# A change to a kernel

A Trainium2 kernel in raw Bass. Each change is traced through the code before it is run; then its result is given, and at the end why.

## The inputs

The reference program's inputs, by name, type and shape:

~~~text
x: float32 [6250, 256]
src: int32 [200000]
dst: int32 [200000]
L0_gnn_W: float32 [256, 256]
L0_gnn_att_src: float32 [4, 64]
L0_gnn_att_dst: float32 [4, 64]
L0_mix_W_qkv: float32 [256, 768]
L0_mix_b_qkv: float32 [768]
L0_mix_W_out: float32 [256, 256]
L0_mix_b_out: float32 [256]
L0_ffn_Wr: float32 [256, 8]
L0_ffn_br: float32 [8]
L0_ffn_W1: float32 [8, 256, 256]
L0_ffn_b1: float32 [8, 256]
L0_ffn_g1: float32 [8, 256]
L0_ffn_be1: float32 [8, 256]
L0_ffn_m1: float32 [8, 256]
L0_ffn_v1: float32 [8, 256]
L0_ffn_W2: float32 [8, 256, 256]
L0_ffn_b2: float32 [8, 256]
L0_ffn_g2: float32 [8, 256]
L0_ffn_be2: float32 [8, 256]
L0_ffn_m2: float32 [8, 256]
L0_ffn_v2: float32 [8, 256]
L0_ffn_Wo: float32 [8, 256, 256]
L0_ffn_bo: float32 [8, 256]
~~~

## The kernel

This version passes the check below. Parts that the changes do not touch are left out, as marked.

~~~python
from contextlib import ExitStack
import numpy as np
import concourse.bass as bass
from concourse import mybir
ALU = mybir.AluOpType
ACT = mybir.ActivationFunctionType
AX = mybir.AxisListType.X
F32 = mybir.dt.float32
BF16 = mybir.dt.bfloat16
I32 = mybir.dt.int32
P = 128
N, D = 6250, 256
HEADS, HD = 4, 64
NB = -(-N // P)
NPAD = NB * P
EDGES = 200000
CH = 4
# ... lines 18 to 20 left out
SV = 8
# ... lines 22 to 27 left out
HC = HD + 1
RW = HEADS * HC
# ... lines 30 to 37 left out
ONE = 1
C_ID, C_IOTA, C_VALID, C_GLAST, C_THR, C_W = 0, P, 2 * P, 2 * P + NB, 2 * P + NB + 1, 2 * P + NB + 2
def bc(ap, axis, n):
    a = ap.unsqueeze(axis)
    shape = list(a.shape)
    shape[axis] = n
    return a.to_broadcast(shape)
# ... lines 45 to 53 left out
class Mem:
# ... lines 55 to 57 left out
    def sb(self, name, shape, dt=F32):
        return self.ctx.enter_context(self.nc.sbuf_tensor(name, shape, dt))
    def ps(self, name, shape, dt=F32):
        return self.ctx.enter_context(self.nc.psum_tensor(name, shape, dt))
# ... lines 62 to 64 left out
    def count(self, name):
# ... lines 66 to 97 left out
def edge_lists(nc, io, dr, K, W):
    with ExitStack() as ctx:
# ... lines 100 to 114 left out
        ps_row = m.ps("ps_row", [P, 512])
        ps_pen = m.ps("ps_pen", [P, 512])
        ps_base = m.ps("ps_base", [P, 512])
        ps_brk = m.ps("ps_brk", [P, 512])
        ps_t = [m.ps(f"ps_t{i}", [P, 512]) for i in range(2)]
        consts_in, first_in, copied, gathered, extra_in = map(m.sem, (
            "consts_in", "first_in", "lists_copied", "extra_gathered", "extra_stored"))
        firsts_f, first_bc, idx_ready, pen_t, rows_ready, rows_bc, base_ready = map(m.count, (
            "firsts_f", "first_bc", "idx_ready", "pen_t", "rows_ready", "rows_bc", "base_ready"))
        tile_in = m.sem("tile_in")
        dch, ones_set, cast, turned, spread = map(m.count, (
            "dve_chain_l", "ones_set_l", "tile_cast", "tile_turned", "tile_spread"))
        m.start_counts(((spread, 3),))
        with nc.Block() as block:
            @block.sync
            def _(sp):
                sp.dma_start(K.cst[:], io["cst"]).then_inc(consts_in, 16)
# ... lines 132 to 156 left out
            def _(pe):
# ... lines 158 to 161 left out
                pe.transpose(ps_pen[0:1, 0:P], cnt[:, 2:3], K.cst[:, C_ID:C_ID + P]).then_inc(pen_t, 1)
# ... lines 163 to 165 left out
                with pe.Fori(0, TT // 2) as i:
                    for q in range(2):
                        pe.wait_ge(cast, ONE + i * 8 + (4 * q + 4))
                        pe.wait_ge(spread, ONE + i * 6 + 3 * q)
                        for k in range(3):
                            pe.transpose(ps_t[q][:, k * P:(k + 1) * P], rawf[q][:, k, :],
                                         K.cst[:, C_ID:C_ID + P]).then_inc(turned, 1)
            @block.vector
            def _(dve):
# ... lines 175 to 183 left out
                link(dve.tensor_copy(K.cstb[:], K.cst[:, 0:2 * P]))
                dve.wait_ge(first_bc, ONE + 1)
                link(dve.tensor_scalar(below[:], ps_row[:, 0:NG], K.cst[:, C_THR:C_THR + 1], None, ALU.is_lt))
                link(dve.tensor_reduce(cnt[:, 0:1], below[:], AX, ALU.add))
                link(dve.tensor_scalar(cnt[:, 1:2], cnt[:, 0:1], -1.0, 0.0, ALU.add, ALU.max))
                link(dve.tensor_scalar(cnt[:, 2:3], cnt[:, 0:1], 0.0, -1.0e6, ALU.is_equal, ALU.mult))
                dve.tensor_copy(gidx[:], cnt[:, 1:2]).then_inc(idx_ready, 1)
                dve.wait_ge(pen_t, ONE + 1)
                link(dve.tensor_scalar(base[:], blkf[:], float(P), None, ALU.mult))
                link(dve.tensor_tensor(base[0:1, NG:NG + NX], base[0:1, NG:NG + NX], ps_pen[0:1, 1:1 + NX], ALU.add))
                link(dve.memset(brk[:], 0.0))
                link(dve.tensor_tensor(brk[0:1, 1:NVT], blkf[0:1, 1:NVT], blkf[0:1, 0:NVT - 1], ALU.is_equal))
                link(dve.memset(brk[0:1, 0:NVT:SV], 0.0))
                link(dve.tensor_scalar(brk[:], brk[:], -1.0, BIG, ALU.add, ALU.mult))
# ... lines 198 to 200 left out
                link(dve.scalar_tensor_tensor(pk, b4[:, :, 3:4], 64.0, b4[:, :, 2:3], ALU.mult, ALU.add))
                link(dve.scalar_tensor_tensor(pk, pk, 64.0, b4[:, :, 1:2], ALU.mult, ALU.add))
                link(dve.scalar_tensor_tensor(K.blk[:].unsqueeze(2), pk, 64.0, b4[:, :, 0:1], ALU.mult, ALU.add))
                dve.wait_ge(rows_bc, ONE + 2)
                dve.tensor_copy(base_bc[:], ps_base[:, 0:NVT]).then_inc(base_ready, 1)
                dve.tensor_copy(K.brk[:], bc(ps_brk[:, 0:NVT].rearrange("p (s v) -> p s v", v=SV), 2, HEADS))\
# ... lines 207 to 209 left out
                def casts(q, i, k):
# ... lines 211 to 215 left out
                    dve.tensor_tensor(rawf[q][:, 2, P - 1:P], rawf[q][:, 2, P - 1:P], K.cst[:, C_GLAST:C_GLAST + 1],
                                      ALU.max).then_inc(cast, 1)
                def spreads(q, i):
                    dve.wait_ge(turned, ONE + i * 6 + (3 * q + 3))
                    at = bass.ds(i * (2 * P) + q * P, P)
                    dve.tensor_tensor(K.rel[:, at].rearrange("p (v j) -> p v j", j=CH),
                                      ps_t[q][:, 0:P].rearrange("p (v j) -> p v j", j=CH),
                                      bc(base_bc[:, bass.ds(i * (2 * P // CH) + q * (P // CH), P // CH)], 2, CH),
                                      ALU.subtract).then_inc(spread, 1)
                    dve.tensor_copy(K.ix[:, at], ps_t[q][:, P:2 * P]).then_inc(spread, 1)
                    dve.tensor_copy(K.last[:, at], ps_t[q][:, 2 * P:3 * P]).then_inc(spread, 1)
# ... lines 227 to 234 left out
def weights(nc, K, W):
    with ExitStack() as ctx:
# ... lines 237 to 243 left out
        ps = [m.ps(f"ps_w{i}", [P, 512]) for i in range(5)]
        bq_ready, bq_turned, dch, turned, wvt_ready, wvo, bvw, bvr_ready, var_ready, std_ready = map(m.count, (
# ... lines 246 to 248 left out
        with nc.Block() as block:
# ... lines 250 to 254 left out
            def _(pe):
                pe.wait_ge(w_in, len(W.loads) * 16)
                for ch in range(2):
                    for kh in range(2):
                        pe.transpose(ps[ch][:, kh * P:(kh + 1) * P],
                                     wqkv[:, kh, 2 * D + ch * P:2 * D + (ch + 1) * P],
                                     K.cst[:, C_ID:C_ID + P]).then_inc(turned, 1)
                pe.wait_ge(wvt_ready, ONE + 2)
                for mh in range(2):
                    for ch in range(2):
                        pe.matmul(ps[2][:, mh * D:(mh + 1) * D], wvt[:, ch, mh, :], wout[:, ch, :],
                                  start=(ch == 0), stop=(ch == 1)).then_inc(wvo, 1)
                pe.wait_ge(bvr_ready, ONE + 1)
                for ch in range(2):
                    pe.matmul(ps[3][:, 0:D], bvr[:, ch, :], wout[:, ch, :],
                              start=(ch == 0), stop=(ch == 1)).then_inc(bvw, 1)
                pe.wait_ge(bq_ready, ONE + 1)
                for kh in range(2):
                    pe.transpose(ps[4][:, kh * P:(kh + 1) * P], K.bq[:, kh * P:(kh + 1) * P],
                                 K.cst[:, C_ID:C_ID + P]).then_inc(bq_turned, 1)
            @block.vector
            def _(dve):
                link = chain(dve, dch)
                dve.wait_ge(w_in, len(W.loads) * 16)
                for kh in range(2):
                    for a in range(2):
                        link(dve.tensor_tensor(prod[:, a, :], K.wcat[:, kh, 0:D], att[:, a, :], ALU.mult))
# ... lines 282 to 287 left out
                link(dve.tensor_scalar(mean[:], mean[:], 1.0 / D, None, ALU.mult))
# ... lines 289 to 295 left out
                dve.tensor_copy(bvr[:], bc(bvc[:], 2, P)).then_inc(bvr_ready, 1)
# ... lines 297 to 300 left out
                link(dve.tensor_tensor(K.bns[:], bnp[:, 2:4, :], std[:], ALU.mult))
                link(dve.tensor_tensor(bnp[:, 0:2, :], bnp[:, 0:2, :], bnp[:, 6:8, :], ALU.subtract))
                link(dve.tensor_tensor(bnp[:, 0:2, :], bnp[:, 0:2, :], K.bns[:], ALU.mult))
                link(dve.tensor_tensor(K.bnb[:], bnp[:, 0:2, :], bnp[:, 4:6, :], ALU.add))
                dve.wait_ge(turned, ONE + 4)
                for ch in range(2):
                    dve.tensor_copy(wvt[:, ch, :, :], ps[ch][:, 0:D].rearrange("p (a b) -> p a b", b=P)).then_inc(wvt_ready, 1)
                dve.wait_ge(wvo, ONE + 4)
                link(dve.tensor_copy(K.wvo[:], ps[2][:].rearrange("p (a b) -> p a b", b=D)))
                dve.wait_ge(bvw, ONE + 2)
                link(dve.tensor_copy(K.bvw[:], ps[3][:, 0:D]))
                link(dve.tensor_tensor(K.cb[:], K.bvw[:], bout[:], ALU.add))
                dve.wait_ge(bq_turned, ONE + 2)
                link(dve.tensor_copy(K.bqc[:], ps[4][:, 0:2 * P:P]))
def project(nc, io, dr, K):
    with ExitStack() as ctx:
# ... lines 317 to 333 left out
        ps_t = [m.ps(f"ps_xt{i}", [P, 512]) for i in range(2)]
        ps_p = [m.ps(f"ps_p{i}", [P, 512]) for i in range(2)]
        ps_k = [m.ps(f"ps_k{i}", [P, 512]) for i in range(2)]
        ps_a = m.ps("ps_a", [P, 512])
        ps_s = m.ps("ps_s", [P, 512])
        settled = m.count("settled_p")
        pad_stored = m.sem("pad_stored")
        x_in, xnt_stored, rows_stored = ([m.sem(f"{n}{q}") for q in range(2)] for n in ("x_in", "xnt_stored", "rows_stored"))
        (set_, stats_d, aggr_d, var_d, std_d, rstd_d, xn_d, turned, xnt_d, proj_d, k_d, rows_d, kb_d, k2_d,
         r1_d, r2_d, r3_d, kn_d, kk_d, sums_d, init_d, fin, dch, end_sq, end_mm, added, col_d, col_mm) = map(m.count, (
# ... lines 344 to 358 left out
        with nc.Block() as block:
# ... lines 360 to 401 left out
            def _(pe):
                pe.wait_ge(set_, ONE + 4)
                pe.matmul(ps_a[:, :], zeros[:, 0:P], zeros[:, :], start=True, stop=False, skip_group_check=True)
                def front(q, t, u):
                    for j in range(IB):
                        pe.wait_ge(xn_d, ONE + t(IB) + (j + 1))
                        pe.wait_ge(xnt_d, ONE + t(IB) + max(j - 1, 0))
                        for kh in range(2):
                            mm = pe.transpose(ps_t[j % 2][:, kh * P:(kh + 1) * P], xn7[q][:, j, kh * P:(kh + 1) * P],
                                              K.cst[:, C_ID:C_ID + P])
# ... lines 412 to 445 left out
            def _(act):
# ... lines 447 to 449 left out
                def back(q, t, u, ahead):
                    for j in range(IB):
# ... lines 452 to 457 left out
                        act.copy(rows7[q][:, j, 0:RW].rearrange("p (h c) -> p h c", c=HC)[:, :, 0:HD],
# ... lines 459 to 473 left out
            def _(dve):
# ... lines 475 to 489 left out
                def norm(q, t, u):
# ... lines 491 to 493 left out
                    for j in range(IB):
                        dve.tensor_scalar(xn7[q][:, j, :], x7[q][:, j, :], mv[:, j, 0:1], var[:, 1, j:j + 1],
                                          ALU.subtract, ALU.mult).then_inc(xn_d, 1)
                def turn(q, t, u):
                    dve.wait_ge(xnt_stored[q], u(16) + 16)
                    for j in range(IB):
                        dve.wait_ge(turned, ONE + t(IB) + (j + 1))
                        dve.tensor_copy(xnt7[q][:, j, :, :].rearrange("p k n -> p (k n)"), ps_t[j % 2][:, 0:2 * P]).then_inc(xnt_d, 1)
# ... lines 502 to 507 left out
                def back(q, t, u, ahead):
# ... lines 509 to 523 left out
                    dve.tensor_tensor(ks7[:, 1, :], ks7[:, 2, :], K.cst[:, bass.ds(t(IB) + C_VALID, IB)], ALU.mult).then_inc(r3_d, 1)
                    dve.wait_ge(r3_d, ONE + t(1) + 1)
                    for j in range(IB):
                        dve.tensor_scalar(k7[:, j, :], k7[:, j, :], ks7[:, 1, j:j + 1], None, ALU.mult).then_inc(kn_d, 1)
                    if ahead:
                        norm(*ahead)
                    dve.wait_ge(rows_d, ONE + t(IB) + IB)
                    settle(dve, settled)
                    at = bass.ds(t(IB), IB)
                    dve.tensor_copy(K.acc[:, at, :], rows7[q][:, :, 0:RW]).then_inc(init_d, 1)
                    dve.tensor_copy(K.state[:, at, :], rows7[q][:, :, RW:RW + 2 * HEADS]).then_inc(init_d, 1)
                    if ahead:
                        turn(*ahead)
                pipeline(dve, front, back)
                link = chain(dve, dch)
                dve.wait_ge(added, ONE + 2 * NI + 2)
                for k, a in enumerate((k_acc, kk_acc)):
                    dve.tensor_reduce(col[:, k, :], a[:].rearrange("p j c -> p c j"), AX, ALU.add).then_inc(col_d, 1)
                dve.wait_ge(sums_d, ONE + NI * IB)
                dve.tensor_copy(att[:], ps_a[:].rearrange("p (a b) -> p a b", b=D)).then_inc(fin, 1)
                dve.wait_ge(col_mm, ONE + 4)
                dve.tensor_copy(ssb[:, 0:4], ps_s[:, 0:4]).then_inc(fin, 1)
                link(dve.memset(K.kvw[:, :, D:D + 1], 1.0))
                dve.wait_ge(end_sq, ONE + 1)
                link(dve.tensor_scalar(ssb[:, 6:8], ssb[:, 4:6], NORM_EPS, float(N) ** 0.5, ALU.max, ALU.mult))
                link(dve.reciprocal(ssb[:, 6:8], ssb[:, 6:8]))
                dve.wait_ge(end_mm, ONE + 4)
                for mh in range(2):
                    link(dve.scalar_tensor_tensor(K.kvw[:, mh, 0:D], K.bvw[:], ssb[:, mh:mh + 1], ps_p[mh][:, 0:D],
                                                  ALU.mult, ALU.add))
                    link(dve.tensor_scalar(K.kvw[:, mh, 0:D], K.kvw[:, mh, 0:D], ssb[:, 6 + mh:7 + mh], None, ALU.mult))
def attend(nc, dr, K):
    with ExitStack() as ctx:
        m = Mem(nc, ctx)
        xg = [m.sb(f"xg{q}", [P, SV, CH, TW]) for q in range(2)]
        idx = [m.sb(f"idx{q}", [P, SV * CH], I32) for q in range(2)]
        hot = [m.sb(f"hot{q}", [P, SV, CH, P], BF16) for q in range(2)]
        hotw = [m.sb(f"hotw{q}", [P, CH, P]) for q in range(2)]
        hot_t = m.sb("hot_t", [P, SV, CH * P], BF16)
        y = [m.sb(f"y{q}", [P, CH, RW]) for q in range(2)]
        dlist = [m.sb(f"dlist{q}", [HEADS * SV, GE], I32) for q in range(2)]
        dbig = m.sb("dbig", [HEADS * SV, GE])
        step_ = m.sb("seg_step", [HEADS * SV, GE])
        asrc = m.sb("asrc", [P, CH, HEADS, SV])
        fmax = m.sb("fmax", [HEADS * SV, GE])
        tails = m.sb("tails", [P, 2, SV, CH, HEADS])
        tail = m.sb("tail", [P, SV, CH, 3 * HEADS + 1], BF16)
        pair_rest = m.sb("pair_rest", [P, 2, HEADS * SV])
        pair = m.sb("pair", [P, 3, 2 * HEADS, SV], BF16)
        st = m.sb("st", [P, 4 + 3 * HEADS * SV])
# ... lines 574 to 585 stand in the diff
        xb_in, mix_out = m.sem("xb_in"), m.sem("mix_out")
        ps_o = [m.ps(f"ps_o{i}", [P, 2 * CH * P], BF16) for i in range(2)]
        ps_y = [m.ps(f"ps_y{i}", [P, 512]) for i in range(2)]
        got = [[m.sem(f"gathered{q}_{v}") for v in range(SV)] for q in range(2)]
        settled = m.count("settled_a")
        dl_in = [m.sem(f"dlist_in{q}") for q in range(2)]
# ... lines 592 to 604 stand in the diff
            return t[:, at:at + HEADS * SV].rearrange("p (h v) -> p h v", v=SV)
        def steps(eng, body):
            with eng.Fori(0, NS // 2) as i:
                for q in range(2):
                    body(q, i, lambda k, q=q, i=i: i * (2 * k) + q * k)
            if NS % 2:
                body(0, NS // 2, lambda k: (NS - 1) * k)
        m.start_counts(((mix_out, 16), (y_d, 2 * SV), (ya_d, 2 * SV), (dbig_d, 1)))
        with nc.Block() as block:
            @block.gpsimd
            def _(pool):
                def body(q, i, n):
                    pool.wait_ge(idx_d, ONE + n(1) + 1)
                    for v in range(SV):
                        pool.wait_ge(y_d, ONE + n(SV) + (v + 1))
                        pool.wait_ge(ya_d, ONE + n(SV) + (v + 1))
                        settle(pool, settled)
                        for j in range(CH):
                            c = v * CH + j
                            pool.indirect_dma_start(
                                xg[q][:, v, j, :], None, dr["table"],
                                bass.IndirectOffsetOnAxis(ap=idx[q][:, c:c + 1], axis=0)).then_inc(got[q][v], 16)
                steps(pool, body)
            @block.sync
            def _(sp):
                def body(q, i, n):
                    sp.wait_ge(qt_d, ONE + n(1))
                    settle(sp, settled)
                    sp.dma_start(xb[:].rearrange("p k n -> p (k n)"),
                                 dr["xnt"][bass.ds(n(1), 1)].rearrange("o p c -> (o p) c")).then_inc(xb_in, 16)
                    sp.wait_ge(dbig_d, ONE + n(1))
                    for h in range(HEADS):
                        sp.dma_start(dlist[q][h * SV:(h + 1) * SV, :],
                                     dr["dst"][bass.ds(n(SV), SV), :]).then_inc(dl_in[q], 16)
                    sp.wait_ge(mixc_d, ONE + n(1) + 1)
                    settle(sp, settled)
                    sp.dma_start(dr["mix"][bass.ds(n(P), P), :], mixed[:]).then_inc(mix_out, 16)
                steps(sp, body)
                sp.wait_ge(mix_out, 16 + 16 * NS)
            @block.scalar
            def _(act):
                def body(q, i, n):
                    act.wait_ge(dl_in[q], i * (16 * HEADS) + 16 * HEADS)
                    act.wait_ge(step_d, ONE + n(2))
                    act.mul(dbig[:], dlist[q][:], BIG).then_inc(dbig_d, 1)
                    for v in range(SV):
                        act.wait_ge(got[q][v], i * (16 * CH) + 16 * CH)
                    act.wait_ge(at_d, ONE + n(CH))
                    act.copy(asrc[:], xg[q][:, :, :, RW:TW].rearrange("p v j h -> p j h v")).then_inc(as_d, 1)
                    act.wait_ge(look_d, ONE + n(1))
                    for p in range(SV // 2):
                        act.wait_ge(ho_d, ONE + n(SV // 2) + (p + 1))
                        act.copy(hot_t[:, 2 * p:2 * p + 2, :].rearrange("p v n -> p (v n)"), ps_o[p % 2][:]).then_inc(ht_d, 1)
                    act.wait_ge(qt_d, ONE + n(1) + 1)
                    act.wait_ge(mix_d, ONE + n(1))
                    act.wait_ge(mix_out, n(16) + 16)
                    for mh in range(2):
                        act.activation(q2t[:, mh, :], ps_q[:, mh * P:(mh + 1) * P], ACT.Square,
                                       bias=K.bqc[:, mh:mh + 1]).then_inc(q2_d, 1)
                    act.wait_ge(q2_d, ONE + n(2) + 2)
                    act.activation(q4t[:], q2t[:], ACT.Square).then_inc(q4_d, 1)
                    act.copy(mixed[:, D + 2:MW], ps_q[:, D:2 * D]).then_inc(vo_d, 1)
                    for v in range(2):
                        widen(v, q, n)
                    act.wait_ge(mix_d, ONE + n(1) + 1)
# ... lines 670 to 687 stand in the diff
                    act.wait_ge(py_d, ONE + n(SV) + max(v - 1, 0))
                    act.copy(hotw[v % 2][:], hot[q][:, v, :, :]).then_inc(hotw_d, 1)
                steps(act, body)
            @block.tensor
            def _(pe):
                ident = K.cst[:, C_ID:C_ID + P]
                def body(q, i, n):
                    pe.wait_ge(fmax_d, ONE + n(1))
                    pe.wait_ge(as_d, ONE + n(1) + 1)
                    for j in range(CH):
                        pe.transpose(ps_t[0:HEADS * SV, j * P:(j + 1) * P],
                                     asrc[:, j, :, :].rearrange("p h v -> p (h v)"), ident).then_inc(at_d, 1)
                    pe.wait_ge(hot_d, ONE + n(4) + 4)
                    for v in range(SV):
                        p = v // 2
                        pe.wait_ge(ht_d, ONE + n(SV // 2) + max(p - 1, 0))
                        for j in range(CH):
                            at = (v % 2 * CH + j) * P
                            mm = pe.transpose(ps_o[p % 2][:, at:at + P], hot[q][:, v, j, :], K.cstb[:, 0:P])
                        if v % 2:
                            mm.then_inc(ho_d, 1)
                    pe.wait_ge(fmax_d, ONE + n(1) + 1)
                    pe.wait_ge(tail_d, ONE + n(2))
                    settle(pe, settled)
                    for j in range(CH):
                        pe.transpose(ps_f[:, j * HEADS * SV:(j + 1) * HEADS * SV], fmax[:, j * P:(j + 1) * P],
                                     ident[0:HEADS * SV, 0:HEADS * SV]).then_inc(ft_d, 1)
                    pe.wait_ge(xb_in, n(16) + 16)
                    pe.wait_ge(mixc_d, ONE + n(1))
                    for mh in range(2):
                        for kh in range(2):
                            mm = pe.matmul(ps_q[:, mh * P:(mh + 1) * P], K.wq[:, kh, mh * P:(mh + 1) * P], xb[:, kh, :],
                                           start=(kh == 0), stop=(kh == 1))
                    for kh in range(2):
                        mm = pe.matmul(ps_q[:, D:2 * D], xb[:, kh, :], K.wvo[:, kh, :], start=(kh == 0), stop=(kh == 1))
                    mm.then_inc(qt_d, 1)
                    pe.wait_ge(tp3_d, ONE + n(1) + 1)
                    pe.wait_ge(sv_d, ONE + n(1))
                    for v in range(SV):
                        for j in range(CH):
                            mm = pe.matmul(ps_m[:, v * NM:(v + 1) * NM], hot[q][:, v, j, :], tail[:, v, j, :],
                                           start=(j == 0), stop=(j == CH - 1))
                    mm.then_inc(sm_d, 1)
                    pe.wait_ge(q4_d, ONE + n(1) + 1)
                    pe.wait_ge(vo_d, ONE + n(1) + 1)
                    for kh in range(2):
                        pe.matmul(ps_q[:, 0:D + 1], q2t[:, kh, :], K.kvw[:, kh, :], start=(kh == 0), stop=(kh == 1))
                    for kh in range(2):
                        mm = pe.matmul(ps_q[:, D + 1:D + 2], q4t[:, kh, :], K.kvw[:, kh, D:D + 1], start=(kh == 0), stop=(kh == 1))
                    mm.then_inc(mix_d, 1)
                    pe.wait_ge(ht_d, ONE + n(SV // 2) + SV // 2)
                    pe.wait_ge(pp_d, ONE + n(8) + 8)
                    pe.wait_ge(s3_d, ONE + n(1))
                    for v in range(SV):
                        for j in range(CH):
                            c = v * CH + j
                            for k in range(3):
                                mm = pe.matmul(ps_l[:, c * 8:c * 8 + 8], hot_t[:, v, j * P:(j + 1) * P], pair[:, k, :, v],
                                               start=(k == 0), stop=(k == 2))
                    mm.then_inc(look_d, 1)
                    for v in range(SV):
                        pe.wait_ge(hotw_d, ONE + n(SV) + (v + 1))
                        pe.wait_ge(y_d, ONE + n(SV) + (2 * SV + v + 1))
                        pe.wait_ge(acc_d, ONE + n(SV) + max(v - 1, 0))
                        for j in range(CH):
                            if j == YV:
                                pe.wait_ge(ya_d, ONE + n(SV) + (2 * SV + v + 1))
                            mm = pe.matmul(ps_y[v % 2][:, 0:RW], hotw[v % 2][:, j, :], y[v % 2][:, j, :],
                                           start=(j == 0), stop=(j == CH - 1))
                        mm.then_inc(py_d, 1)
                steps(pe, body)
            @block.vector
# ... lines 760 to 771 stand in the diff
                    build(part, 0, 0)
                def body(q, i, n):
                    nxt = 1 - q, n(SV * CH) + SV * CH
                    dve.wait_ge(dbig_d, ONE + n(1) + 2)
                    dve.memset(step_[:, 0:1], 0.0).then_inc(step_d, 1)
                    dve.tensor_tensor(step_[:, 1:GE], dbig[:, 0:GE - 1], dbig[:, 1:GE], ALU.subtract).then_inc(step_d, 1)
                    dve.wait_ge(step_d, ONE + n(2) + 2)
                    dve.wait_ge(at_d, ONE + n(CH) + CH)
                    dve.tensor_tensor_scan(fmax[:], step_[:], ps_t[0:flat, :], -BIG, ALU.add, ALU.max).then_inc(fmax_d, 1)
                    words = [dve.value_load(K.blk[0:1, bass.ds(n(2) + k, 1)], min_val=0, max_val=(1 << 24) - 1)
                             for k in range(2)]
                    blk = [nc.s_assert_within(dve.snap((words[v // 4] >> (6 * (v % 4))) & 63), 0, NB - 1, skip_runtime_bounds_check_because="destinations are nodes")
                           for v in range(SV)]
                    last = K.last[:, bass.ds(n(SV * CH), SV * CH)].rearrange("p (v j) -> p v j", j=CH)
                    dve.wait_ge(ft_d, ONE + n(CH) + CH)
                    dve.wait_ge(sm_d, ONE + n(1))
                    kept = ps_f[:, 0:CH * flat].rearrange("p (j h v) -> p h v j", h=HEADS, v=SV)
                    parts = [tail[:, :, :, k * HEADS:(k + 1) * HEADS] for k in range(3)]
                    dve.tensor_tensor(parts[0].rearrange("p v j h -> p h v j"), kept, bc(last, 1, HEADS), ALU.mult).then_inc(tp1_d, 1)
                    dve.tensor_tensor(tails[:, 0].rearrange("p v j h -> p h v j"), kept, bc(last, 1, HEADS), ALU.mult).then_inc(tail_d, 1)
                    dve.tensor_copy(tail[:, :, :, 3 * HEADS], last).then_inc(tail_d, 1)
                    dve.wait_ge(tp1_d, ONE + n(1) + 1)
                    dve.wait_ge(tail_d, ONE + n(2) + 2)
                    dve.tensor_tensor(tails[:, 1], tails[:, 0], parts[0], ALU.subtract).then_inc(msum_d, 1)
                    dve.wait_ge(msum_d, ONE + n(2) + 1)
                    dve.tensor_copy(parts[1], tails[:, 1]).then_inc(tp2_d, 1)
                    dve.wait_ge(tp2_d, ONE + n(1) + 1)
                    dve.tensor_tensor(parts[2], tails[:, 1], parts[1], ALU.subtract).then_inc(tp3_d, 1)
                    dve.wait_ge(saved, ONE + n(SV))
                    dve.wait_ge(look_d, ONE + n(1))
                    dve.wait_ge(hotw_d, ONE + n(SV))
                    settle(dve, settled)
                    if not isinstance(i, int):
                        dve.tensor_copy(idx[q][:], K.ix[:, bass.ds(n(SV * CH) + 2 * SV * CH, SV * CH)]).then_inc(idx_d, 1)
                    build(1, *nxt)
                    for v in range(SV):
                        dve.tensor_copy(st[:, S1:S1 + 2 * flat].rearrange("p (s v) -> p s v", v=SV)[:, :, v:v + 1],
                                        K.state[:, bass.ds(blk[v], 1), :].rearrange("p o s -> p s o")).then_inc(loaded, 1)
                    dve.wait_ge(loaded, ONE + n(SV) + SV)
                    for _ in split(1, st[:, S2:S2 + flat], n):
                        pass
                    dve.wait_ge(sm_d, ONE + n(1) + 1)
                    pm = ps_m[:, 0:SV * NM].rearrange("p (v s) -> p v s", s=NM)
                    dve.tensor_reduce(zz[:, 2, :].rearrange("p (h v) -> p h v", v=SV),
                                      pm[:, :, 0:3 * HEADS].rearrange("p v (k h) -> p h v k", h=HEADS), AX, ALU.add).then_inc(msum_d, 1)
                    dve.tensor_scalar(gone[:].unsqueeze(2), pm[:, :, NM - 1:NM], -1.0, BIG, ALU.add, ALU.mult).then_inc(gone_d, 1)
                    dve.wait_ge(gone_d, ONE + n(1) + 2)
                    dve.wait_ge(msum_d, ONE + n(2) + 2)
                    dve.tensor_tensor(sv_[:].rearrange("p (h v) -> p h v", v=SV), hv(zz[:, 2, :], 0),
                                      bc(gone[:], 1, HEADS), ALU.add).then_inc(sv_d, 1)
                    dve.wait_ge(sv_d, ONE + n(1) + 1)
                    dve.tensor_tensor(sv_[:], sv_[:], st[:, S1:S1 + flat], ALU.max).then_inc(mx_d, 1)
                    dve.wait_ge(mx_d, ONE + n(1) + 1)
                    brk = K.brk[:, bass.ds(n(1), 1), :, :].rearrange("p o h v -> p (o h v)")
                    dve.tensor_tensor_scan(st[:, SN:SN + flat], brk, sv_[:], -BIG, ALU.add, ALU.max).then_inc(run_d, 1)
                    dve.wait_ge(run_d, ONE + n(1) + 1)
                    def save(v):
                        dve.wait_ge(saved, ONE + n(SV) + v)
                        dve.tensor_scalar(K.state[:, bass.ds(blk[v], 1), 0:HEADS].rearrange("p o s -> p s o"),
                                          hv(st, SN)[:, :, v:v + 1], 1.0, None, ALU.mult).then_inc(saved, 1)
                    dve.tensor_tensor(zz[:, 1, :], st[:, SN:SN + flat], st[:, S2:S2 + flat], ALU.add).then_inc(z1_d, 1)
                    dve.tensor_tensor(zz[:, 0, :], st[:, SN - 1:SN - 1 + flat], brk, ALU.add).then_inc(old1, 1)
                    dve.wait_ge(z1_d, ONE + n(1) + 1)
                    dve.scalar_tensor_tensor(zz[:, 1, :], zz[:, 1, :], SLOPE, zz[:, 1, :], ALU.mult, ALU.max).then_inc(lk1_d, 1)
                    dve.wait_ge(old1, ONE + n(1) + 1)
                    dve.tensor_tensor(zz[:, 0, :], zz[:, 0, :], st[:, S1:S1 + flat], ALU.max).then_inc(old_d, 1)
                    dve.wait_ge(lk1_d, ONE + n(1) + 1)
                    link = split(0, zz[:, 1, :], n)
                    next(link)
                    dve.wait_ge(old_d, ONE + n(1) + 1)
                    dve.tensor_tensor(zz[:, 0, :], zz[:, 0, :], st[:, S2:S2 + flat], ALU.add).then_inc(z_d, 1)
                    next(link)
                    dve.wait_ge(z_d, ONE + n(1) + 1)
                    dve.scalar_tensor_tensor(zz[:, 0, :], zz[:, 0, :], SLOPE, zz[:, 0, :], ALU.mult, ALU.max).then_inc(lk_d, 1)
                    next(link)
                    dve.wait_ge(lk_d, ONE + n(1) + 1)
                    dve.wait_ge(fo_d, ONE + n(1))
                    dve.tensor_tensor(zz[:, 3, :], zz[:, 0, :], zz[:, 1, :], ALU.subtract).then_inc(fa_d, 1)
                    next(link)
                    for v in range(SV):
                        save(v)
                    build(2, *nxt)
                    dve.wait_ge(look_d, ONE + n(1) + 1)
# ... lines 855 to 860 stand in the diff
                    dve.wait_ge(s2_d, ONE + n(1) + 1)
                    dve.tensor_tensor(scv, scv, lk[:, :, :, 0:HEADS], ALU.subtract).then_inc(s3_d, 1)
                    dve.wait_ge(s3_d, ONE + n(1) + 1)
                    dve.tensor_scalar(sc[:], sc[:], 0.0, None, ALU.min).then_inc(s4_d, 1)
                    dve.wait_ge(w_d, ONE + n(1) + 1)
                    dve.wait_ge(fo_d, ONE + n(1) + 1)
                    for v in range(SV + 1):
                        if v < SV:
                            dve.wait_ge(py_d, ONE + n(SV) + max(v - 1, 0))
                            dve.tensor_tensor(y[v % 2][:, 0:YV].rearrange("p j (h c) -> p j h c", c=HC),
                                              xg[q][:, v, 0:YV, 0:RW].rearrange("p j (h c) -> p j h c", c=HC),
                                              bc(w[:, v * CH:v * CH + YV, :], 3, HC), ALU.mult).then_inc(y_d, 1)
                        if v == 1:
                            build(3, *nxt)
                            build(0, *nxt)
                        if v > 0:
                            scale(v - 1, blk[v - 1], n)
                            add_up(v - 1, blk[v - 1], n)
                def split(k, src, n):
                    part = [pair[:, t, k * HEADS:(k + 1) * HEADS, :].rearrange("p h v -> p (h v)") for t in range(3)]
                    rest, done = pair_rest[:, k, :], 8 if k == 0 else 4
                    yield dve.tensor_copy(part[0], src).then_inc(pp_d, 1)
                    dve.wait_ge(pp_d, ONE + n(8) + (done - 3))
                    yield dve.tensor_tensor(rest, src, part[0], ALU.subtract).then_inc(pp_d, 1)
                    dve.wait_ge(pp_d, ONE + n(8) + (done - 2))
                    yield dve.tensor_copy(part[1], rest).then_inc(pp_d, 1)
                    dve.wait_ge(pp_d, ONE + n(8) + (done - 1))
                    yield dve.tensor_tensor(part[2], rest, part[1], ALU.subtract).then_inc(pp_d, 1)
                def sums(blk):
# ... lines 890 to 896 stand in the diff
                    dve.tensor_tensor(sums(blk), sums(blk), ps_y[v % 2][:, 0:RW].rearrange("p (h c) -> p h c", c=HC), ALU.add).then_inc(acc_d, 1)
                steps(dve, body)
def experts(nc, io, dr, K):
    with ExitStack() as ctx:
        m = Mem(nc, ctx)
        w1 = m.sb("w1", [P, 2, E, D])
        w2 = m.sb("w2", [P, 2, E, D])
        wo = m.sb("wo", [P, 2, E, D])
        h1 = m.sb("h1", [P, 2, IN_])
        h2 = m.sb("h2", [P, 2, IN_])
        zt = [m.sb(f"zt{q}", [P, 2, IN_]) for q in range(2)]
        yb = [m.sb(f"yb{q}", [P, IB, D]) for q in range(2)]
        x7 = m.sb("x7e", [P, IB, D])
        q7 = m.sb("q7", [P, IB, D])
        t7 = m.sb("t7", [P, IB, MW])
        bo = m.sb("bo", [P, E, D])
        wts = [m.sb(f"wts{q}", [P, IB, E]) for q in range(2)]
        lg = m.sb("lg", [P, IB, E])
        small = m.sb("small", [P, 10, IB])
        den = m.sb("den", [P, IB, HEADS])
        stats = m.sb("stats_e", [P, IB, 6])
        mv = m.sb("mv_e", [P, IB, 2])
        ps_h = [m.ps(f"ps_h{i}", [P, 512]) for i in range(4)]
        ps_y = [m.ps(f"ps_ye{i}", [P, 512]) for i in range(2)]
        ps_n = [m.ps(f"ps_n{i}", [P, 512]) for i in range(2)]
        w_in = [m.sem(f"experts_in{e}") for e in range(E)]
        bo_in, x_in, mix_in, out_d = m.sem("bo_in"), m.sem("x_in_e"), m.sem("mix_in"), m.sem("out_stored")
        names = """node_products node_reads hidden_products hidden_done expert_products expert_added
            q_small1 q_small2 q_root q_small3 q_small4 q_small5 q_small6
            mix_scaled z_based z_const den_done gat_done z_done stats_done_e aggr_done_e var_done_e std_done_e
            rstd_done_e zn_done zt_done lg_done lg_max lg_less lg_exp lg_sum lg_rec wts_done biased settled_e stored"""
        S = {k: m.count("s_" + k) for k in names.split()}
        HALF = (IB + 1) // 2
        NPR = 2 * IB
        HB = 8
        def stages(eng, node, expert):
            for k in range(5):
                node(k, 0, lambda c: 0, None)
            def iteration(q, t, more):
                for e in range(E):
                    expert(e, q, t)
                    if more and e < 5:
                        node(e, 1 - q, lambda c: t(c) + c, t)
                    if e in (5, 6):
                        node(e, q, t, None)
# ... lines 942 to 946 left out
        with nc.Block() as block:
# ... lines 948 to 973 left out
            def _(pe):
                ident = K.cst[:, C_ID:C_ID + P]
# ... lines 976 to 1017 left out
            def _(act):
                def product(k, j, t):
                    act.wait_ge(S["node_products"], ONE + t(NPR) + ((k - 3) * IB + j + 1))
                def node(k, q, t, before):
# ... lines 1022 to 1030 left out
                    elif k == 4:
                        act.wait_ge(S["lg_less"], ONE + t(1) + 1)
                        act.activation(lg[:], lg[:], ACT.Exp).then_inc(S["lg_exp"], 1)
                def expert(e, q, t):
                    done = t(E * HB) + (e * HB)
                    for layer in range(2):
                        for half in range(2):
                            for mh in range(2):
# ... lines 1039 to 1041 left out
                                act.activation((h1, h2)[layer][:, mh, half * HN:(half + 1) * HN], ps_h[g % 4][:, 0:HN],
                                               ACT.Relu, bias=K.bnb[:, layer, c:c + 1], scale=K.bns[:, layer, c:c + 1])\
# ... lines 1044 to 1046 left out
            def _(dve):
# ... lines 1048 to 1054 left out
                def node(k, q, t, before):
                    at = bass.ds(t(IB), IB)
                    if k == 0:
# ... lines 1058 to 1061 left out
                        step("q_small3", t, dve.tensor_tensor(small[:, 5, :], small[:, 2, :], small[:, 4, :], ALU.mult))
                        step("q_small4", t, dve.tensor_scalar(small[:, 6, :], small[:, 5, :], NORM_EPS, None, ALU.max))
                        step("q_small5", t, dve.reciprocal(small[:, 7, :], small[:, 6, :]))
                        step("q_small6", t, dve.tensor_tensor(small[:, 5, :], small[:, 7, :], small[:, 4, :], ALU.mult))
                    elif k in (1, 2):
                        if k == 1:
# ... lines 1068 to 1070 left out
                            step("den_done", t, dve.reciprocal(den[:].unsqueeze(3), K.acc[:, at, :].rearrange("p j (h c) -> p j h c", c=HC)[:, :, :, HD:HC]))
                        for j in range(HALF) if k == 1 else range(HALF, IB):
                            dve.tensor_tensor(yb[q][:, j, :], t7[:, j, D + 2:MW], x7[:, j, :], ALU.add).then_inc(S["z_based"], 1)
                            dve.scalar_tensor_tensor(t7[:, j, 0:D], t7[:, j, 0:D], small[:, 5, j:j + 1], K.cb[:],
                                                     ALU.mult, ALU.add).then_inc(S["mix_scaled"], 1)
                            a = K.acc[:, bass.ds(t(IB) + j, 1), :]
                            dve.tensor_tensor(q7[:, j, :].rearrange("p (h c) -> p h c", c=HD),
                                              a.rearrange("p o (h c) -> p (o h) c", c=HC)[:, :, 0:HD],
                                              bc(den[:, j, :], 2, HD), ALU.mult).then_inc(S["gat_done"], 1)
# ... lines 1080 to 1097 left out
                    elif k == 3:
                        dve.wait_ge(S["std_done_e"], ONE + t(1) + 1)
                        step("rstd_done_e", t, dve.reciprocal(small[:, 9, :], small[:, 9, :]))
                        for j in range(IB):
                            dve.tensor_scalar(x7[:, j, :], yb[q][:, j, :], mv[:, j, 0:1], small[:, 9, j:j + 1],
                                              ALU.subtract, ALU.mult).then_inc(S["zn_done"], 1)
                    elif k == 4:
# ... lines 1105 to 1109 left out
                        dve.tensor_tensor(lg[:], lg[:], bc(small[:, 3, :], 2, E), ALU.subtract).then_inc(S["lg_less"], 1)
# ... lines 1111 to 1113 left out
                        dve.tensor_tensor(wts[q][:], lg[:], bc(small[:, 6, :], 2, E), ALU.mult).then_inc(S["wts_done"], 1)
                    elif k in (5, 6):
# ... lines 1116 to 1119 left out
                        for e in range(E // 2) if k == 5 else range(E // 2, E):
                            dve.wait_ge(S["biased"], ONE + t(E * IB) + e * IB)
                            for j in range(IB):
                                dve.scalar_tensor_tensor(yb[q][:, j, :], bo[:, e, :], wts[q][:, j, e:e + 1], yb[q][:, j, :],
                                                         ALU.mult, ALU.add).then_inc(S["biased"], 1)
                def expert(e, q, t):
# ... lines 1126 to 1131 left out
                    for j in range(IB):
                        dve.wait_ge(S["expert_products"], ONE + t(E * IB) + (e * IB + j + 1))
                        dve.scalar_tensor_tensor(yb[q][:, j, :], ps_y[j % 2][:, 0:D], wts[q][:, j, e:e + 1], yb[q][:, j, :],
                                                 ALU.mult, ALU.add).then_inc(S["expert_added"], 1)
                stages(dve, node, expert)
def graph_layer(nc, io):
    with ExitStack() as ctx:
# ... lines 1139 to 1145 left out
        class K:
            cst = m.sb("cst", [P, C_W])
            cstb = m.sb("cstb", [P, 2 * P], BF16)
# ... lines 1149 to 1155 left out
        with ExitStack() as lists:
            ml = Mem(nc, lists)
            K.rel = ml.sb("rel", [P, NVT * CH], BF16)
# ... lines 1159 to 1161 left out
            K.blk = ml.sb("blk", [1, NVT // 4], I32)
# ... lines 1163 to 1174 left out
def kernel(**inputs):
# ... lines 1176 to 1190 left out
    cst = np.zeros((P, C_W), np.float32)
    cst[:, C_ID:C_ID + P] = np.eye(P)
    cst[:, C_IOTA:C_IOTA + P] = np.arange(P)
    cst[:, C_VALID:C_VALID + NB] = np.arange(NB) * P + np.arange(P)[:, None] < N
    cst[:, C_GLAST] = np.arange(P) % CH == CH - 1
    cst[:, C_THR] = np.arange(P) * P
# ... lines 1197 to 1199 left out
    given = {
        "x": x, "src": edges(a["src"], 0), "dst": edges(a["dst"], NODST), "cst": cst, "cst_row": cst_row,
# ... lines 1202 to 1217 left out
~~~

## The check

Each version is built for the chip and then run in the instruction-level simulator with its race detector on. The run must end, and the outputs must be finite and agree with the reference within bounds. A version can fail by a data race, a semaphore race, a deadlock, NaN or inf, wrong values, a read of memory that it has not written, or a refusal by the build. The simulator fills memory that was never written with NaN and refuses most reads of bytes that still belong to an earlier tile.

## Change 1, to the kernel above

~~~diff
--- before.py
+++ after.py
@@ -574,12 +574,16 @@
         sv_ = m.sb("sv", [P, HEADS * SV])
         gone = m.sb("gone", [P, SV])
         zz = m.sb("zz", [P, 4, HEADS * SV])
-        fo = m.sb("fo", [P, HEADS * SV])
         sc = m.sb("sc", [P, SV * CH * HEADS])
-        w = m.sb("w", [P, SV * CH, HEADS])
+        w_last = m.sb("w_last", [P, SV, HEADS])
         ps_t, ps_fm, ps_l, ps_q = (m.ps(n, [P, 512]) for n in ("ps_at", "ps_fm", "ps_l", "ps_q"))
         NM = 3 * HEADS + 1
-        ps_f, ps_m = ps_fm[:, 0:CH * HEADS * SV], ps_fm[:, CH * HEADS * SV:CH * HEADS * SV + SV * NM]
+        FM = CH * HEADS * SV + SV * NM
+        ps_f, ps_m = ps_fm[:, 0:CH * HEADS * SV], ps_fm[:, CH * HEADS * SV:FM]
+        iota = ps_fm[:, FM:FM + P]
+        LK = SV * CH * 2 * HEADS
+        w = ps_l[:, LK:LK + SV * CH * HEADS].rearrange("p (c h) -> p c h", h=HEADS)
+        fo = ps_l[:, LK + SV * CH * HEADS:LK + SV * CH * HEADS + HEADS * SV]
         xb = m.sb("xb", [P, 2, P])
         q2t, q4t = m.sb("q2t", [P, 2, P]), m.sb("q4t", [P, 2, P])
         mixed = m.sb("mixed", [P, MW])
@@ -592,13 +596,13 @@
         (idx_d, hot_d, dbig_d, step_d, at_d, fmax_d, ft_d, tail_d, sm_d, loaded, gone_d, sv_d, mx_d, run_d,
          saved, old1, old_d, z_d, lk_d, fa_d, fo_d, ho_d, ht_d, look_d, s1_d, s2_d, s3_d, s4_d, w_d,
          vo_d, qt_d, q2_d, q4_d, mix_d, mixc_d, hotw_d, ya_d, msum_d, tp1_d, tp2_d, tp3_d, pp_d, z1_d, lk1_d,
-         y_d, py_d, sc_d, acc_d, as_d) = map(m.count, (
+         y_d, py_d, sc_d, acc_d, as_d, wl_d, iota_d) = map(m.count, (
             "idx_staged", "hot_built", "dst_scaled", "segments_done", "asrc_turned", "fmax_done", "fmax_turned",
             "tails_done", "max_summed", "state_loaded", "gone_done", "sv_done", "max_with_state", "running_max",
             "state_saved", "old_shifted", "old_done", "fold_z", "fold_leaky", "fold_arg", "fold_done", "hot_turned",
             "hot_t_done", "looked_up", "score_z", "score_leaky", "score_less", "score_capped",
             "weights_done", "values_copied", "q_turned", "q_squared", "q_fourth", "mix_products", "mix_copied", "hot_widened", "y_done_act", "max_joined", "tail_first", "tail_second", "tail_third",
-            "pair_parts", "max_shifted", "max_leaky", "y_done", "y_summed", "acc_scaled", "acc_done", "asrc_packed"))
+            "pair_parts", "max_shifted", "max_leaky", "y_done", "y_summed", "acc_scaled", "acc_done", "asrc_packed", "last_weights", "iota_set"))
         YV = CH - 1
         SN, S0, S1, S2 = 1, 1, 1 + HEADS * SV, 1 + 2 * HEADS * SV
         def hv(t, at):
@@ -670,18 +674,20 @@
                     act.copy(mixed[:, 0:D + 2], ps_q[:, 0:D + 2]).then_inc(mixc_d, 1)
                     act.wait_ge(fa_d, ONE + n(1) + 1)
                     act.wait_ge(acc_d, ONE + n(SV))
-                    act.activation(fo[:], zz[:, 3, :], ACT.Exp).then_inc(fo_d, 1)
+                    act.activation(fo, zz[:, 3, :], ACT.Exp).then_inc(fo_d, 1)
                     act.wait_ge(s4_d, ONE + n(1) + 1)
-                    act.activation(w[:], sc[:].rearrange("p (c h) -> p c h", h=HEADS), ACT.Exp).then_inc(w_d, 1)
+                    act.activation(w, sc[:].rearrange("p (c h) -> p c h", h=HEADS), ACT.Exp).then_inc(w_d, 1)
+                    act.activation(w_last[:], sc[:].rearrange("p (v j h) -> p v j h", j=CH, h=HEADS)[:, :, YV, :],
+                                   ACT.Exp).then_inc(wl_d, 1)
                     for v in range(SV):
                         if v >= 2:
                             widen(v, q, n)
-                        act.wait_ge(w_d, ONE + n(1) + 1)
+                        act.wait_ge(wl_d, ONE + n(1) + 1)
                         act.wait_ge(py_d, ONE + n(SV) + max(v - 1, 0))
                         for h in range(HEADS):
                             at = slice(h * HC, (h + 1) * HC)
                             mul = act.activation(y[v % 2][:, YV, at], xg[q][:, v, YV, at], ACT.Copy,
-                                                 scale=w[:, v * CH + YV, h:h + 1])
+                                                 scale=w_last[:, v, h:h + 1])
                         mul.then_inc(ya_d, 1)
                 def widen(v, q, n):
                     act.wait_ge(hot_d, ONE + n(4) + 4)
@@ -760,12 +766,14 @@
             def _(dve):
                 dve.memset(st[:], 0.0).then_inc(gone_d, 1)
                 dve.wait_ge(gone_d, ONE + 1)
+                dve.tensor_copy(iota, K.cst[:, C_IOTA:C_IOTA + P]).then_inc(iota_d, 1)
+                dve.wait_ge(iota_d, ONE + 1)
                 flat = HEADS * SV
                 def build(part, q, at):
                     k = SV // 4
                     rel = K.rel[:, bass.ds(at + part * (k * CH), k * CH)]
                     dve.tensor_tensor(hot[q][:, part * k:(part + 1) * k, :, :].rearrange("p v j n -> p (v j) n"),
-                                      bc(K.cstb[:, P:2 * P], 1, k * CH), bc(rel, 2, P), ALU.is_equal).then_inc(hot_d, 1)
+                                      bc(iota, 1, k * CH), bc(rel, 2, P), ALU.is_equal).then_inc(hot_d, 1)
                 for q in range(2):
                     dve.tensor_copy(idx[q][:], K.ix[:, q * SV * CH:(q + 1) * SV * CH]).then_inc(idx_d, 1)
                 for part in range(4):
@@ -855,6 +863,7 @@
                     lk = ps_l[:, 0:SV * CH * 2 * HEADS].rearrange("p (v j s) -> p v j s", j=CH, s=2 * HEADS)
                     scv = sc[:].rearrange("p (v j h) -> p v j h", j=CH, h=HEADS)
                     dve.wait_ge(w_d, ONE + n(1))
+                    dve.wait_ge(wl_d, ONE + n(1))
                     dve.tensor_tensor(scv, xg[q][:, :, :, RW:TW], lk[:, :, :, HEADS:2 * HEADS], ALU.add).then_inc(s1_d, 1)
                     dve.wait_ge(s1_d, ONE + n(1) + 1)
                     dve.scalar_tensor_tensor(sc[:], sc[:], SLOPE, sc[:], ALU.mult, ALU.max).then_inc(s2_d, 1)
@@ -890,7 +899,7 @@
                     return K.acc[:, bass.ds(blk, 1), :].rearrange("p o (h c) -> p (o h) c", c=HC)
                 def scale(v, blk, n):
                     dve.wait_ge(acc_d, ONE + n(SV) + v)
-                    dve.tensor_tensor(sums(blk), sums(blk), bc(hv(fo, 0)[:, :, v], 2, HC), ALU.mult).then_inc(sc_d, 1)
+                    dve.tensor_tensor(sums(blk), sums(blk), bc(fo.rearrange("p (h v) -> p h v", v=SV)[:, :, v], 2, HC), ALU.mult).then_inc(sc_d, 1)
                 def add_up(v, blk, n):
                     dve.wait_ge(sc_d, ONE + n(SV) + (v + 1))
                     dve.wait_ge(py_d, ONE + n(SV) + (v + 1))
~~~

### Trace

1. Hunks in order.
   - Allocation: `fo` and `w` leave SBUF. `w` becomes `ps_l` columns 256 to 383 and `fo` columns 384 to 415. `iota` becomes `ps_fm` columns 232 to 359. `w_last` [P, 8, 4] is new in SBUF.
   - Counters: `wl_d` and `iota_d` are added, with their two names.
   - ACT: both Exp outputs go to PSUM; a third Exp fills `w_last`. The Copy with `scale=` now reads `w_last` and waits on `wl_d`.
   - DVE prologue: `iota` is copied from `K.cst`, and `build` reads it in place of `K.cstb[:, P:2 * P]`.
   - DVE score part: one more wait, on `wl_d`.
   - DVE `scale`: reads `fo` through a rearranged PSUM view.

2. Do the columns fit? LK = 8·4·2·4 = 256, plus 128 is 384, plus 32 is 416, under 512 fp32. FM = 4·4·8 + 8·13 = 128 + 104 = 232, plus 128 is 360, under 512. The bank count is unchanged: `ps_t`, `ps_fm`, `ps_l`, `ps_q`, two `ps_o` (1024 bf16 = 2 KiB each) and two `ps_y` make eight. SBUF shrinks by 640 bytes per partition (`fo` 128, `w` 512) and gains 128. Space closes.

3. Are the new operands legal? The Trainium skill's PSUM page lets VectorE take at most one tensor input from PSUM. `build` has `iota` in PSUM and `rel` in SBUF; the `y` product has `xg` in SBUF and `w` in PSUM; `scale` has `sums(blk)` in SBUF and `fo` in PSUM. Each has one. PSUM writes are fp32, a 4-byte dtype, from ACT and DVE. No GpSimd instruction or DMA touches the moved tensors. The views match: `w` is [P, 32, 4], and `fo.rearrange(...)[:, :, v]` is [P, 4], broadcast to 65.

4. Is `iota` written before it is read? `dve.tensor_copy(iota, ...)` increments `iota_d`, and `dve.wait_ge(iota_d, ONE + 1)` stands before the first `build`. The copy occurs once, so its data must survive all steps. PE writes in `ps_fm` name columns 0 to 231 only. A `start=True` matmul clears status bits in the bank, not data, and `iota` is never an accumulation target. The values 0 to 127 persist.

5. Do the new counts add up? `wl_d` rises once per step. ACT waits for `ONE + n(1) + 1` after its own Exp of that step, so the y multiplication reads a finished `w_last`. DVE's `wait_ge(wl_d, ONE + n(1))` holds the rewrite of `sc` until the previous step's third Exp has read it. At step 0 that is `ONE`, the starting value. The next step's rewrite of `w_last` comes after `s4_d` of that step; the Copies reading it were issued earlier on ACT and counted by `ya_d`. PE waits `ya_d` before the last y product of each v, and DVE waits `py_d` in `add_up` for all eight v before the next step. No cycle arises: the third Exp needs only `s4_d`, as the second does.

6. Now the shared bank `ps_fm`. Its PE writers are the `ft` transposes into `ps_f` and the matmuls into `ps_m`. Its DVE readers are `kept`, `pm` and now every `build`. Can an `ft` transpose overlap a `build`? At step 0 PE first passes `pe.wait_ge(hot_d, ONE + 4)`, which counts the four prologue builds. At step 1 it asks for `ONE + 8`: builds 1, 2, 3 and 0 made during step 0. DVE then issues no other build until it has passed `ft_d`. That pair is ordered.

7. Can a `ps_m` matmul overlap a `build`? Step 0, n(k) = 0. PE's conditions are `pe.wait_ge(tp3_d, ONE + 1)` and `pe.wait_ge(sv_d, ONE)`, the second already true. The DVE sequence after `parts[2]` increments `tp3_d` is:
   - `wait_ge(saved, ONE)`, true at the start;
   - `wait_ge(look_d, ONE)`, true;
   - `wait_ge(hotw_d, ONE)`, true;
   - `settle(dve, settled)`, whose body is left out, though it names DVE and its own counter, not `sm_d`;
   - the `idx` copy in the looped steps;
   - `build(1, *nxt)`, which reads `iota` over all 128 partitions.

   `dve.wait_ge(sm_d, ONE + n(1) + 1)` stands only after this build, the eight state copies and the split. PE waits for nothing that `build(1)` increments: its `hot_d` wait was for `ONE + 4`, already met. So 32 matmuls into `ps_fm` columns 128 to 231 and a 1024-element DVE read of `ps_fm` columns 232 to 359 are both released by the same `tp3_d` completion.

8. Do disjoint columns make that harmless? The Trainium skill's PSUM page says no: TensorE writing and VectorE reading one bank and quadrant together is a collision at any address in the bank, with no arbitration. Before the change `build` read SBUF, so this pair did not exist. In a middle step, n(1) = 10, the waits are `tp3_d` ≥ ONE + 11 against `saved` ≥ ONE + 80, `look_d` ≥ ONE + 10 and `hotw_d` ≥ ONE + 80. All three concern the previous step, so the same window opens. The last step also builds before `sm_d`.

9. The other builds: `build(2)` follows the `sm_d` wait, and PE's next `ps_fm` write needs a later `fmax_d`. `build(3)` and `build(0)` are likewise clear. Only `build(1)` is exposed.

10. Now `ps_l`. ACT writes `fo` after `fa_d` ≥ ONE + 1 and the previous `acc_d`. PE's look-up matmuls write columns 0 to 255 after `pp_d` ≥ ONE + 8, and the eighth increment is issued just after `fa_d` by the final `next(link)`. PE's wait list is `ht_d`, `pp_d` and `s3_d`; `fo_d` is absent. ACT's is `fa_d` and `acc_d`; `look_d` is absent. So ACT and PE can write one bank together: a second unordered pair. The write of `w` is safe from PE, because `s4_d` follows DVE's `look_d` wait. DVE's reads of `w` and `fo` come after `w_d` and `fo_d`, and PE's next look-up needs a later `pp_d`.

11. Ranking: the `ps_m` matmuls against `build(1)` in step 0 come first, with both sides released by one event, so overlap is close to certain. The `fo` write against the look-up follows in the same step. No deadlock, illegal operand or unwritten read was found. The forecast is a PSUM bank conflict, reported as a data race.

Verdict before the run: it fails with a data race (chance of passing: 4 in 100).

### Result

The version failed with a data race.

~~~text
PsumBankConflict: PSUM bank conflict (core 0): DVE READ(ps_fm) and the earlier PE WRITE(ps_fm) both use PSUM bank 1, partitions 0-31, and nothing orders them: the earlier instruction is PE instruction #521 and engine DVE is only synchronized with PE instructions through #499.
Prior Instruction I-2742 :  PE Matmult out=[dt.float32@ps_fm_set+167:[[512, 128], [1, 13]]] in=[dt.bfloat16@tail_set+195:[[416, 128], [1, 13]], dt.bfloat16@hot0_set+1920:[[4096, 128], [1, 128]]] start_tensor_calc=False stop_tensor_calc=True tile_size=(128, 128) tile_position=(0, 0) 
Current Instruction I-3642 : DVE TensorTensor out=[dt.bfloat16@hot1_set+1024:[[4096, 128], [1, 1024]]] in=[dt.float32@ps_fm_set+232:[[512, 128], [0, 8], [1, 128]], dt.bfloat16@rel_set:R[DVE_tmp_3647][[1792, 128], [1, 8], [0, 128]]] op=AluOpType.is_equal  update:S[hot_built]++1
~~~

## Trying a fix

Step 7 found this pair: the DVE read of `ps_fm` from column 232 into `hot1` is `build(1)`, and PE #521 writes `ps_m`, while DVE is synchronized only through #499. PE must wait for the fifth `hot_d`. Step 10's `fo` write needs a PE wait on `fo_d`, which also protects DVE's `lk` read.

~~~diff
--- before.py
+++ after.py
@@ -729,4 +729,5 @@
                     mm.then_inc(qt_d, 1)
                     pe.wait_ge(tp3_d, ONE + n(1) + 1)
+                    pe.wait_ge(hot_d, ONE + n(4) + 5)
                     pe.wait_ge(sv_d, ONE + n(1))
                     for v in range(SV):
@@ -744,4 +745,5 @@
                     pe.wait_ge(ht_d, ONE + n(SV // 2) + SV // 2)
                     pe.wait_ge(pp_d, ONE + n(8) + 8)
+                    pe.wait_ge(fo_d, ONE + n(1) + 1)
                     pe.wait_ge(s3_d, ONE + n(1))
                     for v in range(SV):
~~~

`build(1)` needs only earlier steps' counts, so PE can wait for it without a cycle; `build(2)` already follows `sm_d`. ACT's `fo` write needs `fa_d` and the previous `acc_d`, neither of which needs this step's look-up. With `fo_d` ahead of the look-up, PE writes and DVE's `lk` read follow the `fo` write. No space is added. The remaining risks are the left-out body of `settle` and long-lived data in a bank whose written-bits matmuls clear. Chance of passing: 85 in 100.

The patched version passed the check.

The run passed, so the patched version has no race that the check reports; it was not run on a chip. The patch cures the fault by order, giving up the overlap of `build(1)` with the `ps_m` matmuls, and of the `fo` write with the look-up. The `fo_d` wait was not tested alone. "`build(1)` needs only earlier steps' counts" is false: DVE first passes this step's `ft_d`, whose transposes PE issues before the new wait.

## Why change 1 failed

The rule that decides is the message's and that of the Trainium skill's PSUM page: accesses from two engines to one bank and quadrant must be ordered, even at disjoint columns. Before the change `build` read `K.cstb` and ACT wrote `fo` in SBUF, so neither pair existed.

Where the accesses overlap on a chip, that page gives status 1004 and mostly wrong data for the colliding read. How often they would overlap there was not measured.

The trace in hindsight. The forecast was right. Step 7, with the bank rule in step 8, decided it. The message settles the doubt over the left-out body of `settle`: it did not order the pair.

False in step 7, and repeated in step 11: "both released by the same `tp3_d` completion". Only PE waits on `tp3_d` there; DVE merely issues `build(1)` later on its own queue.

Step 10's second fault follows from the printed waits, but the failing run stopped before showing it. The step omitted a third pair: DVE's reads of `lk` precede its current-step `fo_d` wait, so they too were unordered with ACT's `fo` write. In the patched version both pairs are ordered, since PE waits for `fo_d` before the look-up and DVE waits for `look_d` before it reads `lk`.

To carry over. When a constant or small tensor moves into unused columns of a PSUM bank, list every engine that touches any column of that bank, and find the waits that order each cross-engine pair sharing a quadrant of it, reads that formerly went to SBUF included.
